# Message phase on the Tensor Engine: row-tiled factor products split into a straight and a crossed half, with half of a force step issued between them

A Trainium2 kernel in raw Bass, reviewed for correctness before it was run.

## The reference

~~~python
import numpy as np
import jax
import jax.numpy as jnp
def _softmax(x, axis=-1):
    return jax.nn.softmax(x, axis=axis)
def _gelu(x):
    return jax.nn.gelu(x, approximate=True)
def _silu(x):
    return jax.nn.silu(x)
def _sigmoid(x):
    return jax.nn.sigmoid(x)
def _layernorm(x, axis=-1, eps=1e-05):
    m = jnp.mean(x, axis=axis, keepdims=True)
    v = jnp.var(x, axis=axis, keepdims=True)
    return (x - m) / jnp.sqrt(v + eps)
def _scatter_add(tgt, idx, src, axis=0):
    return tgt.at[idx].add(src)
def _segment_sum(src, seg, n):
    return jax.ops.segment_sum(src, seg, n)
kernel_name = 'mk_hybrid_d1_jaxref_r8_ecb210'
def setup_inputs(seed: int=0):
    np.random.seed(seed)
    _w = jnp.asarray
    def _L0_attn_a_setup():
        import jax, jax.numpy as jnp
        import numpy as np
        import math
        HEADS = 16
        LN_EPS = 1e-05
        def _layernorm(x, w, b):
            mu = jnp.mean(x, axis=-1, keepdims=True)
            var = jnp.mean((x - mu) ** 2, axis=-1, keepdims=True)
            return (x - mu) * jax.lax.rsqrt(var + LN_EPS) * w + b
        key = jax.random.key(seed)
        ks = jax.random.split(key, 8)
        b, t, e = (2, 256, 128)
        s = e // HEADS
        sc = 1.0 / math.sqrt(e)
        inp = {'x': jax.random.normal(ks[0], (b, t, e), dtype=jnp.float32), 'Wk': jax.random.normal(ks[1], (e, e), dtype=jnp.float32) * sc, 'Wq': jax.random.normal(ks[2], (e, e), dtype=jnp.float32) * sc, 'Wv': jax.random.normal(ks[3], (e, e), dtype=jnp.float32) * sc, 'Wo': jax.random.normal(ks[4], (e, e), dtype=jnp.float32) * sc, 'bo': jnp.zeros((e,), dtype=jnp.float32), 'kln_w': jnp.ones((s,), dtype=jnp.float32), 'kln_b': jnp.zeros((s,), dtype=jnp.float32), 'qln_w': jnp.ones((s,), dtype=jnp.float32), 'qln_b': jnp.zeros((s,), dtype=jnp.float32)}
        return inp
    _L0_attn_a_in = _L0_attn_a_setup()
    def _L0_attn_b_setup():
        import jax, jax.numpy as jnp
        import numpy as np
        BSZ, SEQ, DZ = (4, 256, 128)
        C, R = (16, 64)
        SCALE = 0.03125
        REG_H = 1.0
        key = jax.random.key(seed)
        k1, k2, k3 = jax.random.split(key, 3)
        qz = jax.random.normal(k1, (BSZ, SEQ, DZ), dtype=jnp.float32)
        ternary_factor_u = jax.random.normal(k2, (C * R, DZ), dtype=jnp.float32) * 0.02
        ternary_factor_v = jax.random.normal(k3, (C * R, DZ), dtype=jnp.float32) * 0.02
        return {'qz': qz, 'ternary_factor_u': ternary_factor_u, 'ternary_factor_v': ternary_factor_v}
    _L0_attn_b_in = _L0_attn_b_setup()
    def _L0_ffn_setup():
        import jax, jax.numpy as jnp
        import numpy as np
        HIDDEN = 128
        INTER = 512
        NUM_EXPERTS = 8
        TOP_K = 2
        EPS = 1e-05
        def _layer_norm(x, g, b):
            m = jnp.mean(x, axis=-1, keepdims=True)
            v = jnp.mean(jnp.square(x - m), axis=-1, keepdims=True)
            return (x - m) * jax.lax.rsqrt(v + EPS) * g + b
        key = jax.random.key(seed)
        ks = jax.random.split(key, 8)
        s = 0.02
        return {'x': jax.random.normal(ks[0], (4, 256, HIDDEN), dtype=jnp.float32), 'ln1_g': jnp.ones((HIDDEN,), jnp.float32), 'ln1_b': jnp.zeros((HIDDEN,), jnp.float32), 'attn_w': jax.random.normal(ks[1], (HIDDEN, HIDDEN), jnp.float32) * s, 'ln2_g': jnp.ones((HIDDEN,), jnp.float32), 'ln2_b': jnp.zeros((HIDDEN,), jnp.float32), 'gate_w': jax.random.normal(ks[2], (NUM_EXPERTS, HIDDEN), jnp.float32) * s, 'gate_proj': jax.random.normal(ks[3], (NUM_EXPERTS, INTER, HIDDEN), jnp.float32) * s, 'up_proj': jax.random.normal(ks[4], (NUM_EXPERTS, INTER, HIDDEN), jnp.float32) * s, 'down_proj': jax.random.normal(ks[5], (NUM_EXPERTS, HIDDEN, INTER), jnp.float32) * s}
    _L0_ffn_in = _L0_ffn_setup()
    _d = {'L0_attn_a_x': _L0_attn_a_in['x'], 'L0_attn_a_Wk': _L0_attn_a_in['Wk'], 'L0_attn_a_Wq': _L0_attn_a_in['Wq'], 'L0_attn_a_Wv': _L0_attn_a_in['Wv'], 'L0_attn_a_Wo': _L0_attn_a_in['Wo'], 'L0_attn_a_bo': _L0_attn_a_in['bo'], 'L0_attn_a_kln_w': _L0_attn_a_in['kln_w'], 'L0_attn_a_kln_b': _L0_attn_a_in['kln_b'], 'L0_attn_a_qln_w': _L0_attn_a_in['qln_w'], 'L0_attn_a_qln_b': _L0_attn_a_in['qln_b'], 'L0_attn_b_ternary_factor_u': _L0_attn_b_in['ternary_factor_u'], 'L0_attn_b_ternary_factor_v': _L0_attn_b_in['ternary_factor_v'], 'L0_ffn_ln1_g': _L0_ffn_in['ln1_g'], 'L0_ffn_ln1_b': _L0_ffn_in['ln1_b'], 'L0_ffn_attn_w': _L0_ffn_in['attn_w'], 'L0_ffn_ln2_g': _L0_ffn_in['ln2_g'], 'L0_ffn_ln2_b': _L0_ffn_in['ln2_b'], 'L0_ffn_gate_w': _L0_ffn_in['gate_w'], 'L0_ffn_gate_proj': _L0_ffn_in['gate_proj'], 'L0_ffn_up_proj': _L0_ffn_in['up_proj'], 'L0_ffn_down_proj': _L0_ffn_in['down_proj']}
    _x0 = _d['L0_attn_a_x']
    _d['L0_attn_a_x'] = jax.random.normal(jax.random.fold_in(jax.random.key(seed), 1), (4, 1024, 128), dtype=_x0.dtype)
    del _x0
    return _d
def reference(L0_attn_a_x, L0_attn_a_Wk, L0_attn_a_Wq, L0_attn_a_Wv, L0_attn_a_Wo, L0_attn_a_bo, L0_attn_a_kln_w, L0_attn_a_kln_b, L0_attn_a_qln_w, L0_attn_a_qln_b, L0_attn_b_ternary_factor_u, L0_attn_b_ternary_factor_v, L0_ffn_ln1_g, L0_ffn_ln1_b, L0_ffn_attn_w, L0_ffn_ln2_g, L0_ffn_ln2_b, L0_ffn_gate_w, L0_ffn_gate_proj, L0_ffn_up_proj, L0_ffn_down_proj):
    def _L0_attn_a_ref(x, Wk, Wq, Wv, Wo, bo, kln_w, kln_b, qln_w, qln_b):
        import jax, jax.numpy as jnp
        import numpy as np
        import math
        HEADS = 16
        LN_EPS = 1e-05
        def _layernorm(x, w, b):
            mu = jnp.mean(x, axis=-1, keepdims=True)
            var = jnp.mean((x - mu) ** 2, axis=-1, keepdims=True)
            return (x - mu) * jax.lax.rsqrt(var + LN_EPS) * w + b
        b, t, e = x.shape
        h = HEADS
        s = e // h
        scale = 1.0 / math.sqrt(s)
        k = (x @ Wk).reshape(b, t, h, s)
        q = (x @ Wq).reshape(b, t, h, s)
        v = (x @ Wv).reshape(b, t, h, s)
        k = _layernorm(k, kln_w, kln_b)
        q = _layernorm(q, qln_w, qln_b)
        dot = jnp.einsum('bqhs,bkhs->bhqk', q, k) * scale
        causal = jnp.tril(jnp.ones((t, t), dtype=bool))
        dot = jnp.where(causal, dot, -jnp.inf)
        attn = jax.nn.softmax(dot, axis=-1)
        out = jnp.einsum('bhqk,bkhs->bqhs', attn, v).reshape(b, t, e)
        return out @ Wo + bo
    def _L0_attn_b_ref(qz, ternary_factor_u, ternary_factor_v):
        import jax, jax.numpy as jnp
        import numpy as np
        BSZ, SEQ, DZ = (4, 256, 128)
        C, R = (16, 64)
        SCALE = 0.03125
        REG_H = 1.0
        bsz, seq_len, _ = qz.shape
        qz_u = qz @ ternary_factor_u.T * SCALE
        qz_v = qz @ ternary_factor_v.T * SCALE
        qz_u = qz_u.reshape(bsz, seq_len, C, R).transpose(0, 2, 1, 3)
        qz_v = qz_v.reshape(bsz, seq_len, C, R).transpose(0, 2, 1, 3)
        message_F = jnp.einsum('bcsr,bctr->bcst', qz_u, qz_v)
        qh = jax.nn.sigmoid(message_F / REG_H)
        qh_v1 = jnp.einsum('bcst,bctr->bcsr', qh, qz_v)
        qh_v2 = jnp.einsum('bcst,bcsr->bctr', qh, qz_u)
        qh_v1 = qh_v1.transpose(0, 2, 1, 3).reshape(bsz, seq_len, C * R)
        qh_v2 = qh_v2.transpose(0, 2, 1, 3).reshape(bsz, seq_len, C * R)
        message_G = (qh_v1 @ ternary_factor_u + qh_v2 @ ternary_factor_v) * SCALE
        return message_G
    def _L0_ffn_ref(x, ln1_g, ln1_b, attn_w, ln2_g, ln2_b, gate_w, gate_proj, up_proj, down_proj):
        import jax, jax.numpy as jnp
        import numpy as np
        HIDDEN = 128
        INTER = 512
        NUM_EXPERTS = 8
        TOP_K = 2
        EPS = 1e-05
        def _layer_norm(x, g, b):
            m = jnp.mean(x, axis=-1, keepdims=True)
            v = jnp.mean(jnp.square(x - m), axis=-1, keepdims=True)
            return (x - m) * jax.lax.rsqrt(v + EPS) * g + b
        B, S, H = x.shape
        h = x + jnp.einsum('bsh,oh->bso', _layer_norm(x, ln1_g, ln1_b), attn_w)
        t = _layer_norm(h, ln2_g, ln2_b).reshape(-1, H)
        T = t.shape[0]
        logits = jnp.einsum('th,eh->te', t, gate_w)
        top_vals, top_idx = jax.lax.top_k(logits, TOP_K)
        rw = jax.nn.softmax(top_vals, axis=-1)
        comb = jnp.zeros((T, NUM_EXPERTS), dtype=t.dtype)
        comb = comb.at[jnp.arange(T)[:, None], top_idx].add(rw)
        out = jnp.zeros_like(t)
        for e in range(NUM_EXPERTS):
            g = jnp.einsum('th,ih->ti', t, gate_proj[e])
            u = jnp.einsum('th,ih->ti', t, up_proj[e])
            oe = jnp.einsum('ti,hi->th', jax.nn.silu(g) * u, down_proj[e])
            out = out + comb[:, e:e + 1] * oe
        return h + out.reshape(B, S, H)
    x = L0_attn_a_x
    x = x + _L0_attn_a_ref(_layernorm(x, axis=-1), L0_attn_a_Wk, L0_attn_a_Wq, L0_attn_a_Wv, L0_attn_a_Wo, L0_attn_a_bo, L0_attn_a_kln_w, L0_attn_a_kln_b, L0_attn_a_qln_w, L0_attn_a_qln_b)
    x = x + _L0_ffn_ref(_layernorm(x, axis=-1), L0_ffn_ln1_g, L0_ffn_ln1_b, L0_ffn_attn_w, L0_ffn_ln2_g, L0_ffn_ln2_b, L0_ffn_gate_w, L0_ffn_gate_proj, L0_ffn_up_proj, L0_ffn_down_proj)
    x = x + _L0_attn_b_ref(_layernorm(x, axis=-1), L0_attn_b_ternary_factor_u, L0_attn_b_ternary_factor_v)
    x = x + _L0_ffn_ref(_layernorm(x, axis=-1), L0_ffn_ln1_g, L0_ffn_ln1_b, L0_ffn_attn_w, L0_ffn_ln2_g, L0_ffn_ln2_b, L0_ffn_gate_w, L0_ffn_gate_proj, L0_ffn_up_proj, L0_ffn_down_proj)
    return x
_drawn_inputs = setup_inputs
def setup_inputs(seed=0):
    import zlib
    import numpy as np
    out = dict(_drawn_inputs(seed))
    spreads = {'L0_attn_a_bo': (0.0, 0.1),
     'L0_attn_a_kln_w': (1.0, 0.6),
     'L0_attn_a_kln_b': (0.0, 0.8),
     'L0_attn_a_qln_w': (1.0, 0.6),
     'L0_attn_a_qln_b': (0.0, 0.677),
     'L0_ffn_ln1_g': (1.0, 0.2),
     'L0_ffn_ln1_b': (0.0, 0.417),
     'L0_ffn_ln2_g': (1.0, 0.6),
     'L0_ffn_ln2_b': (0.0, 0.8)}
    factors = {'L0_attn_b_ternary_factor_u': 8.0,
     'L0_attn_b_ternary_factor_v': 8.0,
     'L0_ffn_gate_w': 8.0,
     'L0_ffn_gate_proj': 8.0,
     'L0_ffn_up_proj': 8.0,
     'L0_ffn_down_proj': 8.0}
    for name, (base, spread) in spreads.items():
        noise = np.random.default_rng([zlib.crc32(name.encode()), seed]).standard_normal(out[name].shape)
        drawn = base * np.exp(spread * noise) if base else spread * noise
        out[name] = jnp.asarray(drawn.astype(out[name].dtype))
    for name, factor in factors.items():
        out[name] = (out[name] * factor).astype(out[name].dtype)
    return out
~~~

## The kernel before

This version failed with a data race:

~~~text
PsumBankConflict: PSUM bank conflict (core 0): PE WRITE(m_unit1) and the earlier PE WRITE(m_unit1) both use PSUM bank 7, partitions 0-31, and nothing orders them: the earlier instruction is PE instruction #4578 and engine PE is only synchronized with PE instructions through #4576. PSUM collision: two Tensor Engine matmuls from different row tiles (stationary operands at SBUF partitions 64 and 0, tiling mode 64x128) write the same PSUM bank quadrant (partitions 0-127 and 0-127) without ordering. The PE array runs different row tiles of one tiling mode concurrently; on trn2 this is NRT error 1004 (PSUM_COLLISION) at 4 or more fp32 columns per matmul and silently wrong sums at 1-2 columns. Order the two with a semaphore wait, or put them on different banks. (neuron-cc's scheduler fences such pairs, in a pass concourse does not run; Tile serializes the accesses to each PSUM bank.)
Prior Instruction I-19592 :  PE Matmult out=[dt.float32@m_unit1_set:[[512, 128], [1, 512]]] in=[dt.float32r@m_zT_hi_set+66048:[[1024, 64], [1, 512]], dt.float32r@m_w_lo0_set+8192:[[128, 64], [1, 128]]] start_tensor_calc=True stop_tensor_calc=False tile_size=(64, 128) tile_position=(64, 0) 
Current Instruction I-19593 :  PE Matmult out=[dt.float32@m_unit1_set:[[512, 128], [1, 512]]] in=[dt.float32r@m_zT_hi_set+512:[[1024, 64], [1, 512]], dt.float32r@m_w_lo0_set:[[128, 64], [1, 128]]] start_tensor_calc=False stop_tensor_calc=False tile_size=(64, 128) tile_position=(0, 0) 
~~~

Parts that the change does not touch are left out, as marked.

~~~python
from contextlib import ExitStack
import concourse.bass as bass
from concourse import mybir
F32 = mybir.dt.float32
F32R = mybir.dt.float32r
BF16 = mybir.dt.bfloat16
U32 = mybir.dt.uint32
I32 = mybir.dt.int32
ALU = mybir.AluOpType
ACT = mybir.ActivationFunctionType
AX = mybir.AxisListType
P = 128
BATCH, SEQ, DIM = 4, 1024, 128
TILES = SEQ // P
ALL = BATCH * TILES
HALF = 512
EPS = 1e-5
HEADS, HD = 16, 8
GROUP = 4
GROUPS = HEADS // GROUP
STACK = P // GROUP
MASKED = -1e30
CH, RANK = 16, 64
MSG_SCALE = 0.03125
EXPERTS, INTER = 8, 512
BLOCKS = INTER // P
UNITS = EXPERTS * BLOCKS
GTOK = 4
TOP = 2
UNROLL = 8
HALVES = 2
FULL_NB = TOP * ALL // HALVES - (EXPERTS - 1)
HALF_NB = TOP * ALL // HALVES + EXPERTS - 1
NB = TOP * ALL + EXPERTS - 1
RING = 4
SCATTERS = 10
RESULTS = 26
GOES = 32
ROW = DIM + 2
DUMP = TOP * ALL * P
CLEARED = range(0, NB, RING)
HEAD_COLS = DIM + 2 * EXPERTS
ZONES = 3
EARLY_SENDS = 32
# ... lines 45 to 66 left out
MOMENT_LINKS = 6
# ... lines 68 to 98 left out
def setup_phase(nc, d, k):
    with ExitStack() as ctx, ExitStack() as phase:
        def sb(name, shape, dt=F32):
            return ctx.enter_context(nc.sbuf_tensor(name, shape, dt))
        sems = []
        def sem(name):
            sems.append(ctx.enter_context(nc.semaphore(name)))
# ... lines 106 to 110 left out
        vec_rows = ctx.enter_context(nc.psum_tensor("vec_rows", [P, HALF], F32))
        small_turned = ctx.enter_context(nc.psum_tensor("small_turned", [P, HALF], F32))
        row_numbers = ctx.enter_context(nc.psum_tensor("row_numbers", [P, HALF], F32))
# ... lines 114 to 124 left out
        gate_ps, weight_ps = (ctx.enter_context(nc.psum_tensor(n, [P, HALF], F32)) for n in ("gate_ps", "weight_ps"))
# ... lines 126 to 261 left out
def attention_phase(nc, d, k):
    RINGS = 6
    HALVES_OF = 2
    HALF_T = TILES // HALVES_OF
    SCORE_UNITS, MAX_UNITS = 38, 39
    UNITS_AHEAD = 3 + TILES + 4 + MAX_UNITS + 2
    UNITS_BEFORE = UNITS_AHEAD + SCORE_UNITS + MAX_UNITS + 4 + 1 + 2
    UNITS_BATCH = GROUPS * (SCORE_UNITS + MAX_UNITS + 4 + 2 + 2) + 2 + TILES + 2 + 2
    EARLY = ALL // HALVES
    EARLY_GROUPS = EARLY // GTOK
    ROUTE = EARLY * EXPERTS
    COLS = GTOK * DIM
    STEPS = ((0, 3), (3, 6), (6, 9), (9, 12), (12, 14), (14, 16))
    STEP_TILES = 3
    HEAD_STAGES, EARLY_UNITS = 5, 12
    with ExitStack() as ctx, ExitStack() as phase:
        def sb(name, shape, dt=F32):
            return ctx.enter_context(nc.sbuf_tensor(name, shape, dt))
        sems = []
        def sem(name):
            sems.append(ctx.enter_context(nc.semaphore(name)))
# ... lines 283 to 286 left out
        SQUARES, SCALES = 2 * TILES * HEADS * HD, 2 * TILES * HEADS
# ... lines 288 to 305 left out
        OPENING_TILES = (range(0, 2), range(2, 4), range(4, 8))
# ... lines 307 to 327 left out
        banks = [ctx.enter_context(nc.psum_tensor(f"a_bank{i}", [P, HALF], F32)) for i in range(RINGS)]
        o_acc = ctx.enter_context(nc.psum_tensor("a_o_acc", [P, SEQ], F32))
# ... lines 330 to 365 left out
        SCORES, MAXES = list(score_units()), list(max_units())
        assert len(SCORES) == SCORE_UNITS and len(MAXES) == MAX_UNITS
        LAST_OF = [max(i for i, s in enumerate(SCORES) if s[0] == j) for j in range(TILES)]
        DIAGONAL = {max(i for i, s in enumerate(SCORES) if s[0] == j and s[3] == j * P): j for j in range(TILES)}
        FIRST_HIGH = min(i for i, s in enumerate(SCORES) if s[3] == HALF)
        MAXES_LOW = sum(1 for m in MAXES if m[0] < HALF_T)
        WEIGHED_AFTER = {LAST_OF[1]: (0,), LAST_OF[2]: (1,), LAST_OF[3]: (2,), LAST_OF[4]: (3,), LAST_OF[6]: (4, 5)}
        WEIGHED_LATE = (6, 7)
        MOVED = {4: HALF}
# ... lines 375 to 377 left out
        PLACE = (1, 3, 5, 7, 9, 11, 13, 15, 16, 17, 19, 21, 22, 23, 24, 26, 28, 30, 32, 34, 35, 36, 36, 37)
        HEAD_AT = {(0, 12): 0, (0, 20): 1, (0, 28): 2, (1, 4): 3, (1, 13): 4, (1, 22): 5}
        ONCE_AT = {(0, 0): ("half_moments", 0), (0, 5): ("half_dev", 0), (0, 8): ("half_scales", 0), (1, 33): ("second_moments", 0),
# ... lines 381 to 383 left out
        SENT_AT = [(3, i) for i in range(9, SCORE_UNITS, 2)] + [(4, i) for i in range(0, SCORE_UNITS, 2)]
# ... lines 385 to 463 left out
        def stage_of(b, g):
            G = GROUPS * b + g - (GROUPS * BATCH - HEAD_STAGES)
# ... lines 466 to 542 left out
        def _(pe):
# ... lines 544 to 558 left out
            def project(u, t, z_made=()):
                out = u.next()
                u.wait_empty(pe, *z_made)
                pe.matmul(out[:, 0:3 * DIM], zT[:, t * P:(t + 1) * P], k["w_qkv"][:, :], start=True, stop=True).then_inc(unit_full, 1)
            def turn_keys(u, nb, g, n):
                pe.wait_ge(stack_ready, GROUPS * nb + g + 1)
# ... lines 565 to 590 left out
            def weigh(u, b, g, j, made):
                G = GROUPS * b + g
# ... lines 593 to 711 left out
        def _(act):
# ... lines 713 to 721 left out
            def empty_z(u, tiles):
                src = u.next()
                u.wait_full(act)
                act.copy(zT[:, tiles[0] * P:(tiles[-1] + 1) * P], src[:, 0:len(tiles) * P]).then_inc(u.free(), 1)
            def projected(u, t):
                src = u.next()
# ... lines 728 to 834 left out
        def _(pool):
# ... lines 836 to 894 left out
            def group(u, b, g, prev, prep, follows, projects=()):
                G = GROUPS * b + g
# ... lines 897 to 1267 left out
def moe_phase(nc, d, k, name, first_time, out_dram=None):
    GROUPS_ALL = ALL // GTOK
    HALF_GROUPS = GROUPS_ALL // HALVES
    COLS = GTOK * DIM
    DOWNS = EXPERTS
    CHUNKS = 3 * EXPERTS
    RAWS = 12
    FACTOR_PARTS = CH * DIM // HALF
    HALF_TILES = ALL // HALVES
    FLAT = HALF_TILES * EXPERTS
    SENT = TOP * HALF_TILES
    SEND_FROM, SCATTER_FROM, EACH = 4, 20, 2
    PAIRS = GTOK // 2
    AHEAD, TURNS = 2, 3
    GROUPS_BEFORE = HALF_GROUPS
    BACK_AFTER, ADDS_FROM, ADDS_PAIR = HALF_NB + 12, HALF_NB + 7, 3
    with ExitStack() as ctx, ExitStack() as phase:
        def sb(n, shape, dt=F32):
            return ctx.enter_context(nc.sbuf_tensor(f"{name}_{n}", shape, dt))
        sems = []
        def sem(n):
            sems.append(ctx.enter_context(nc.semaphore(f"{name}_{n}")))
            return sems[-1]
        def pair(n):
            return [ctx.enter_context(nc.psum_tensor(f"{name}_{n}{i}", [P, HALF], F32)) for i in range(2)]
        LAST = ALL - TILES
# ... lines 1294 to 1334 left out
        t_turn, y_ps = (ctx.enter_context(nc.psum_tensor(f"{name}_{n}", [P, HALF], F32)) for n in ("t_turn", "y_ps"))
# ... lines 1336 to 1363 left out
        PIECES = 2
        PIECE = UNITS * P // PIECES
        KEPT = UNITS * P // HALF
# ... lines 1367 to 1387 left out
        def _(sp):
# ... lines 1389 to 1419 left out
            if first_time:
                for rows, src in ((slice(0, RANK), "u"), (slice(RANK, P), "v")):
                    sp.dma_start(factors[rows], d[src].rearrange("(c r) z -> r c z", r=RANK)).then_inc(factors_in, 16)
            sp.wait_ge(sent[0], 16 * SENT)
            for n in range(UNROLL):
# ... lines 1425 to 1578 left out
        def _(act):
# ... lines 1580 to 1597 left out
            def weight_high(c):
# ... lines 1599 to 1602 left out
                else:
                    act.copy(w_hi[mat][:, cols], out[c % 2][:, :]).then_inc(weight_hi, 1)
            def head(a):
                mine = groups(a)
# ... lines 1607 to 1708 left out
        def _(dve):
# ... lines 1710 to 1720 left out
            def weight_low(c):
                e, mat, cols = chunk(c)
                dve.wait_ge(weight_hi, c + 1)
                dve.tensor_tensor(w_lo[mat][:, cols], out[c % 2][:, :], w_hi[mat][:, cols].bitcast(F32), ALU.subtract).then_inc(weight_free, 1)
            def head(a):
                for i, g in enumerate(groups(a)):
# ... lines 1727 to 1801 left out
            def blocks_of(a, counts):
# ... lines 1803 to 1819 left out
                while reach < made:
                    dve.tensor_copy(dst[:, 0:reach], src[:, 0:reach])
                    link(dve.tensor_tensor(dst[:, reach:], src[:, reach:], src[:, 0:made - reach], ALU.add))
                    src, dst, reach = dst, flat_reach[dst is flat_reach[0]], 2 * reach
                return src
            def placed(a, upto):
# ... lines 1826 to 1962 left out
def message_phase(nc, k):
    PAIRS = TILES // 2
    SIDE = TILES // 2
    MOVES = 16
    LAST_BY_DVE = ((0, 0), (1, 1))
    LAST_BY_ACT = ((2, 2), (3, 3), (3, 0), (3, 1))
    LAST_MOVED = [[(i, j) for i in (2 * a, 2 * a + 1) for j in range(4) if (i, j) not in LAST_BY_DVE + LAST_BY_ACT] for a in range(2)]
    CHANNELS = BATCH * CH
    LATE = ALL // HALVES
    GROUPS_LATE = (ALL - LATE) // GTOK
    ADDING = {(0, 0): 0, (0, 1): 1, (0, CH - 1): 2, (1, 0): 3}
    EARLY = ALL // HALVES
    EARLY_GROUPS = EARLY // GTOK
    COLS = GTOK * DIM
    ROUTED = BATCH // HALVES
    STEPS = ((0, 3), (3, 6), (6, 9), (9, 12), (12, 14), (14, 16))
    SCALED_AT, STEPS_FROM, SECOND_AT, KEPT_FROM = 2, 4, 11, 13
    COUNT_AT, SENT_FROM, SENDS_EACH = 2, 4, 3
    with ExitStack() as ctx, ExitStack() as phase:
        def sb(n, shape, dt=F32):
            return ctx.enter_context(nc.sbuf_tensor(f"m_{n}", shape, dt))
        sems = []
        def sem(n):
            sems.append(ctx.enter_context(nc.semaphore(f"m_{n}")))
            return sems[-1]
        def ps(n, width):
            return ctx.enter_context(nc.psum_tensor(f"m_{n}", [P, width], F32))
        mean, spread, work, dev, rstd = (sb(n, [P, ALL]) for n in ("mean", "spread", "work", "dev", "rstd"))
        swapped_uv = sb("swapped_uv", [P, CH * DIM])
        z = sb("z", [P, TILES, DIM])
        zT_hi, zT_lo = sb("zT_hi", [P, SEQ], F32R), sb("zT_lo", [P, SEQ], F32R)
        w_hi, w_lo = ([sb(f"{n}{i}", [P, P], F32R) for i in range(2)] for n in ("w_hi", "w_lo"))
        uv32 = sb("uv32", [P, SEQ])
        own, swapped_uv_st = ([sb(f"{n}{i}", [P, 2, SEQ], F32R) for i in range(2)] for n in ("own", "swap"))
        (own_hi, own_lo), (swap_hi, swap_lo) = ([[t[:, a, :] for t in both] for a in range(2)] for both in (own, swapped_uv_st))
        tok = [sb(f"tok{i}", [P, 2, TILES, RANK]) for i in range(2)]
        sig = [[sb(f"sig{i}{s}", [P, SEQ]) for s in range(2)] for i in range(2)]
        turned = [sb(f"turned{g}", [P, 4, 4, 8, STACK]) for g in range(2)]
# ... lines 2001 to 2009 left out
        ROUTE = EARLY * EXPERTS
# ... lines 2011 to 2028 left out
        v2_ps, v1_ps = ps("v2_ps", HALF), ps("v1_ps", HALF)
        unit = [ps(f"unit{i}", HALF) for i in range(2)]
        link_sem, var_ready, dev_ready, z_ready, z_full, zT_high, zT_ready = (
            sem(n) for n in ("link", "var_ready", "dev_ready", "z_ready", "z_full", "zT_high", "zT_ready"))
        w_high, w_ready, uv_full, uv_taken, lo_ready, tok_full, targets_tok_taken = (
            sem(n) for n in ("w_high", "w_ready", "uv_full", "uv_taken", "lo_ready", "tok_full", "targets_tok_taken"))
        sources_tok_taken = sem("sources_tok_taken")
        f_full, sig_ready, p2_done, turn_ready, p1_done = (
            sem(n) for n in ("f_full", "sig_ready", "p2_done", "turn_ready", "p1_done"))
        v2_taken, v1_taken, fin_w_ready, fin_full, msg_added, msg_full, x_added = (
            sem(n) for n in ("v2_taken", "v1_taken", "fin_w_ready", "fin_full", "msg_added", "msg_full", "x_added"))
# ... lines 2040 to 2042 left out
        half_stats, half_var, half_dev, half_scaled = (sem(n) for n in ("half_stats", "half_var", "half_dev", "half_scaled"))
        plain_part, plain_done, early_summed, rows_kept = (sem(n) for n in ("plain_part", "plain_done", "early_summed", "rows_kept"))
        head_normed, head_turned, head_normT_ready, head_product, head_taken, head_stats = (
            sem(n) for n in ("head_normed", "head_turned", "head_normT_ready", "head_product", "head_taken", "head_stats"))
        second_var, second_dev, second_scaled = (sem(n) for n in ("second_var", "second_dev", "second_scaled"))
        chosen_ready, counts_full, counts_taken, places_ready = (
            sem(n) for n in ("chosen_ready", "counts_full", "counts_taken", "places_ready"))
        landed = [sem(f"landed{i}") for i in range(2)]
        scattered = k["scattered", "f1"]
        sems.extend(scattered)
        sems.extend(k["sent", "f1"])
        swapped = [sem(f"swapped{i}") for i in range(2)]
        high_swapped = sem("high_swapped")
        left_full, left_ready = sem("left_full"), sem("left_ready")
        shuffled = [sem(f"shuffled{g}") for g in range(2)]
        last_moved, last_kept = ([sem(f"{n}{a}") for a in range(2)] for n in ("last_moved", "last_kept"))
        block = phase.enter_context(nc.Block())
        def permuted(tile, h):
            return tile.rearrange("p (s q a) -> p q s a", s=TILES, a=STACK)[:, 2 * h:2 * h + 2, :, :]
        def natural(tile):
            return tile.rearrange("p (q s a) -> p q s a", q=2, a=STACK)
        def tile_of(tile, st):
            return tile[:, st * P:(st + 1) * P]
        def channels(eng, body):
            for b in range(BATCH):
                if b >= ROUTED:
                    for c in range(CH):
                        body(b, c, b * CH + c, c % 2)
                    continue
                for c in range(2):
                    body(b, c, b * CH + c, c)
                with eng.Fori(1, CH // 2 - 1) as cc:
                    for p in range(2):
                        body(b, 2 * cc + p, b * CH + 2 * cc + p, p)
                for c in (CH - 2, CH - 1):
                    body(b, c, b * CH + c, c % 2)
        def first(n):
            return isinstance(n, int) and n == 0
        def final(n):
            return isinstance(n, int) and n == CHANNELS - 1
        def at(c, number):
            return isinstance(c, int) and c == number
        def turned_step(b, c):
            return c - STEPS_FROM if b == ROUTED and STEPS_FROM <= c < STEPS_FROM + len(STEPS) else None
# ... lines 2087 to 2093 left out
        def _(sp):
            for to, of in ((slice(0, RANK), slice(RANK, P)), (slice(RANK, P), slice(0, RANK))):
                sp.dma_start(swapped_uv[to, :], k["uv"][of, :]).then_inc(factors_swapped, 16)
            def swap(m, p):
                sp.wait_ge(lo_ready, m + 1)
                dst, src = swap_lo[p], own_lo[p]
                sp.dma_start(dst[0:RANK, :].bitcast(F32), src[RANK:P, :].bitcast(F32)).then_inc(swapped[p], 16)
                sp.dma_start(dst[RANK:P, HALF:SEQ].bitcast(F32), src[0:RANK, HALF:SEQ].bitcast(F32)).then_inc(swapped[p], 16)
            def shuffle(n, g, first_move, moves):
                for move in range(first_move, moves):
# ... lines 2104 to 2120 left out
            def body(b, c, n, p):
                if b == 0 and at(c, CH - 2):
                    sp.wait_ge(token_done, 2 * GTOK)
                    for g in range(2, GROUPS_LATE):
                        bring_back(g)
                sp.wait_ge(turn_ready, 8 * n + 4)
                shuffle(n, 0, 0, 6)
                if not final(n):
                    swap(n + 1, 1 - p)
                shuffle(n, 0, 6, MOVES)
                sp.wait_ge(turn_ready, 8 * n + 8)
                if final(n):
                    shuffle_last()
                else:
                    shuffle(n, 1, 0, MOVES)
            channels(sp, body)
        @block.tensor
        def _(pe):
            def turn_z(b):
                for i in range(2):
                    if b:
                        pe.wait_ge(msg_added, 2 * (b * CH - 3) + i + 1)
                    pe.wait_ge(z_ready, 2 * b + i + 1)
                    for t in range(4):
                        mm = pe.transpose(unit[i][:, t * P:(t + 1) * P], z[:, 4 * i + t, :], k["ident"][:, :])
                    mm.then_inc(z_full, 1)
            def factors(m, p, b, c):
                pe.wait_ge(w_ready, m + 1)
                if at(c, 0):
                    pe.wait_ge(zT_ready, 2 * b + 2)
                if not (isinstance(m, int) and m < 3):
                    pe.wait_ge(msg_added, 2 * (m - 3) + 2)
                for w, zT in ((w_lo, zT_hi), (w_hi, zT_hi), (w_hi, zT_lo)):
                    for crossed in range(2):
                        for s in range(2):
                            i, rows = s ^ crossed, slice(s * RANK, (s + 1) * RANK)
                            start, stop = w is w_lo and not crossed, zT is zT_lo and bool(crossed)
                            mm = pe.matmul(unit[i][:, :], w[p][rows, :], zT[rows, i * HALF:(i + 1) * HALF], start=start, stop=stop)
                            if stop:
                                mm.then_inc(uv_full, 1)
            def head_turn(m, i):
                pe.wait_ge(uv_taken, 2 * m + 1)
                pe.wait_ge(head_normed, i + 1)
                for j in range(STEPS[i][1] - STEPS[i][0]):
                    mm = pe.transpose(unit[0][:, j * P:(j + 1) * P], head_norm[:, j * DIM:(j + 1) * DIM], k["ident"][:, :])
                mm.then_inc(head_turned, 1)
            def head_products(n, i):
                pe.wait_ge(msg_added, 2 * (n - 2) + 2)
                pe.wait_ge(head_normT_ready, i + 1)
                for j in range(STEPS[i][1] - STEPS[i][0]):
                    mm = pe.matmul(unit[1][:, j * HEAD_COLS:(j + 1) * HEAD_COLS], head_normT[:, j * P:(j + 1) * P], k["head_w"][:, :],
                                   start=True, stop=True)
                mm.then_inc(head_product, 1)
            def count(n):
                pe.wait_ge(msg_added, 2 * (n - 2) + 2)
                pe.wait_ge(chosen_ready, 1)
                flat = chosen.rearrange("p t e -> p (t e)")
                pe.matmul(unit[1][:, 0:ROUTE], k["below"][:, :], flat, start=True, stop=True)
                pe.matmul(unit[1][:, ROUTE:2 * ROUTE], k["ones"][:, :], flat, start=True, stop=True).then_inc(counts_full, 1)
            def by_token(m):
                pe.wait_ge(uv_taken, 2 * m + 2)
                for t in range(TILES):
                    for a in range(2):
                        rows = slice(a * RANK, (a + 1) * RANK)
                        to, part = unit[a][:, t * RANK:(t + 1) * RANK], tile_of(uv32[rows, :], t)
                        if t:
                            mm = pe.transpose(to, part, k["ident"][rows, rows])
                        else:
                            mm = pe.matmul(to, part, k["ident"][rows, rows], start=True, stop=True)
                        if t == TILES - 1:
                            mm.then_inc(tok_full, 1)
            def forces(n, j, p):
                if j == 0:
                    pe.wait_ge(swapped[p], 16 * (n - p) + 32)
                    pe.wait_ge(high_swapped, n + 1)
                if j % 2:
                    pe.wait_ge(sig_ready, 8 * n + 2 * j)
                for h in range(2):
                    if j % 2 == 0 and not (first(n) and j == 0):
                        if h == 0:
                            pe.wait_ge(left_ready, 2 * n + j // 2)
                        else:
                            pe.wait_ge(sig_ready, 8 * n + 2 * j)
                    cols = slice(h * HALF, (h + 1) * HALF)
                    for lhs, rhs, start, stop in ((0, 1, True, False), (1, 1, False, False), (1, 0, False, True)):
                        for s in range(2):
                            rows = slice(s * RANK, (s + 1) * RANK)
                            u, v = ((own_lo, own_hi), (swap_lo, swap_hi))[s][lhs][p], ((swap_lo, swap_hi), (own_lo, own_hi))[s][rhs][p]
                            mm = pe.matmul(f_ps[s][:, cols], tile_of(u[rows, :], j + s * SIDE), v[rows, cols], start=start, stop=stop)
                    if j % 2 and h == 0:
                        mm.then_inc(left_full, 1)
                mm.then_inc(f_full, 1)
            def onto_targets(n, j, p):
                if j == 0:
                    pe.wait_ge(targets_tok_taken, n + 1)
                    if not first(n):
                        pe.wait_ge(v2_taken, n)
                pe.wait_ge(sig_ready, 8 * n + 2 * j + 2)
                for s in range(2):
                    for h in range(2):
                        mm = pe.matmul(v2_ps[h * RANK:(h + 1) * RANK, :], tok[p][:, 0, j + s * SIDE, :],
                                       sig[j % 2][s][:, h * HALF:(h + 1) * HALF], start=(j == 0 and s == 0), stop=(j == PAIRS - 1 and s == 1))
                mm.then_inc(p2_done, 1)
            def onto_sources(n, g, p):
# ... lines 2225 to 2228 left out
                for jj in range(TILES):
                    for h in range(2):
                        mm = pe.matmul(v1_ps[h * RANK:(h + 1) * RANK, g * 2 * P:(g + 1) * 2 * P], tok[p][:, 1, jj, :],
                                       sigT[g][:, :, 2 * h:2 * h + 2, jj, :].rearrange("p i s a -> p s i a"), start=(jj == 0), stop=(jj == TILES - 1))
                mm.then_inc(p1_done, 1)
            def onto_last_sources(n, p):
                for a in range(2):
# ... lines 2236 to 2240 left out
                    for jj in range(TILES):
                        for h in range(2):
                            to = v1_ps[h * RANK:(h + 1) * RANK, 2 * P:4 * P].rearrange("r (s i a) -> r s i a", s=2, a=STACK)[:, :, mine, :]
                            mm = pe.matmul(to, tok[p][:, 1, jj, :],
                                           sigT[1][:, mine, 2 * h:2 * h + 2, jj, :].rearrange("p i s a -> p s i a"), start=(jj == 0), stop=(jj == TILES - 1))
                mm.then_inc(p1_done, 1)
            def message(n, emptied):
# ... lines 2248 to 2252 left out
                for part, w, src in ((0, fin_lo, v1T_hi), (0, fin_hi, v1T_hi), (0, fin_hi, v1T_lo),
                                     (1, fin_lo, v2T_hi), (1, fin_hi, v2T_hi), (1, fin_hi, v2T_lo)):
                    for s in range(2):
                        rows = slice(s * RANK, (s + 1) * RANK)
                        last = part == 1 and src is v2T_lo
                        mm = pe.matmul(unit[s][:, :], w[rows, part ^ s, :], src[rows, :], start=(part == 0 and w is fin_lo), stop=last)
                        if last:
                            mm.then_inc(fin_full, 1)
            def turn_message(b):
                pe.wait_ge(msg_added, 2 * (b + 1) * CH)
                for i in range(2):
                    if b + 1 < BATCH:
                        pe.wait_ge(uv_taken, 2 * ((b + 1) * CH + 2) + i + 1)
                    for t in range(4):
                        mm = pe.transpose(unit[i][:, t * P:(t + 1) * P], msgT[:, (4 * i + t) * P:(4 * i + t + 1) * P], k["ident"][:, :])
                    mm.then_inc(msg_full, 1)
            turn_z(0)
            factors(0, 0, 0, 0)
            by_token(0)
            def body(b, c, n, p):
                turned, taken = turned_step(b, c), taken_step(b, c)
                forces(n, 0, p)
                if not first(n):
                    onto_targets(n - 1, 2, 1 - p)
                    onto_targets(n - 1, 3, 1 - p)
                    if at(c, CH - 1) and b + 1 < BATCH:
                        turn_z(b + 1)
                    if taken is not None:
                        head_products(n, taken)
                    if sent_at(b, c, COUNT_AT):
                        count(n)
                    onto_sources(n - 1, 0, 1 - p)
                forces(n, 1, p)
                if taken is not None:
                    pe.wait_ge(head_taken, 2 * taken + 2)
                if sent_at(b, c, COUNT_AT):
                    pe.wait_ge(counts_taken, 1)
                if not final(n):
                    factors(n + 1, 1 - p, b + (1 if at(c, CH - 1) else 0), (c + 1) % CH if isinstance(c, int) else c + 1)
                forces(n, 2, p)
                onto_targets(n, 0, p)
                onto_targets(n, 1, p)
                if turned is not None:
                    head_turn(n + 1, turned)
                if not first(n):
                    onto_sources(n - 1, 1, 1 - p)
                if turned is not None:
                    pe.wait_ge(head_normT_ready, turned + 1)
                if at(c, 1) and b:
                    turn_message(b - 1)
                    pe.wait_ge(x_added, 2 * b)
                if not final(n):
                    by_token(n + 1)
                forces(n, 3, p)
                if not first(n):
                    if final(n):
                        message(n - 1, [(msg_added, 2 * (n - 2) + 2)])
                    else:
# ... lines 2311 to 2319 left out
        def _(act):
# ... lines 2321 to 2324 left out
            def high_z(b):
                for i in range(2):
                    act.wait_ge(z_full, 2 * b + i + 1)
                    act.copy(permuted(zT_hi[:, :], i), natural(unit[i][:, :])).then_inc(zT_high, 1)
            def empty_factors(m, p):
                if not first(m):
                    act.wait_ge(lo_ready, m)
                for i in range(2):
                    cols = slice(i * HALF, (i + 1) * HALF)
                    act.wait_ge(uv_full, 2 * m + 2)
                    act.copy(uv32[:, cols], unit[i][:, :])
                    act.copy(own_hi[p][:, cols], unit[i][:, :]).then_inc(uv_taken, 1)
            def empty_sources_tokens(m, p):
                act.wait_ge(tok_full, 2 * m + 2)
                act.copy(tok[p][:, 1, :, :].rearrange("p t r -> p (t r)"), unit[1][:, :]).then_inc(sources_tok_taken, 1)
            def swap_high(m, p):
                act.wait_ge(uv_taken, 2 * m + 2)
                act.copy(swap_hi[p][0:RANK, :], uv32[RANK:P, :])
                act.copy(swap_hi[p][RANK:P, HALF:SEQ], uv32[0:RANK, HALF:SEQ]).then_inc(high_swapped, 1)
            def halved_sigmoids(n, j):
                if not (first(n) and j == 1):
                    act.wait_ge(p2_done, 4 * n + j - 1)
                    act.wait_ge(turn_ready, 8 * n + 2 * j - 2)
                for h in range(2):
# ... lines 2349 to 2351 left out
                    else:
                        act.wait_ge(f_full, 4 * n + j + 1)
                    for s in range(2):
                        ins = act.activation(sig[1][s][:, cols], f_ps[s][:, cols], ACT.Sigmoid)
# ... lines 2356 to 2359 left out
            def sigmoids(n, j):
                act.wait_ge(f_full, 4 * n + j + 1)
                if not (first(n) and j < 2):
                    act.wait_ge(p2_done, 4 * n + j - 1)
# ... lines 2364 to 2384 left out
            def head_turned_rows(i):
# ... lines 2386 to 2388 left out
                cols = slice(0, (STEPS[i][1] - STEPS[i][0]) * P)
                act.activation(head_normT[:, cols], unit[0][:, cols], ACT.Identity, bias=k["ident"][:, P - 1:P],
                               scale=k["below"][:, P - 1:P]).then_inc(head_normT_ready, 1)
            def keep_rows(i):
# ... lines 2393 to 2401 left out
            def body(b, c, n, p):
                turned = turned_step(b, c)
                if b == 1 and at(c, CH - 2):
                    deviation(1)
                sigmoids(n, 0)
                if not first(n):
                    high_targets(n - 1)
                    if at(c, CH - 1) and b + 1 < BATCH:
                        high_z(b + 1)
                    high_sources(n - 1, 0)
                if routed_at(b, c, SCALED_AT + 1):
                    act.wait_ge(half_var, 1)
                    half_deviations(act, k, 0).then_inc(half_dev, 1)
                if turned is not None:
                    head_rows(turned)
                if routed_at(b, c, SECOND_AT + 1):
                    act.wait_ge(second_var, 1)
                    act.activation(rstd2[:, :], spread2[:, :], ACT.Sqrt).then_inc(second_dev, 1)
                if isinstance(c, int) and 0 <= (b - ROUTED) * CH + c - KEPT_FROM < EARLY // 2:
                    keep_rows((b - ROUTED) * CH + c - KEPT_FROM)
                halved_sigmoids(n, 1)
                if not final(n):
                    empty_factors(n + 1, 1 - p)
                sigmoids(n, 2)
                if turned is not None:
                    head_turned_rows(turned)
                if not final(n):
                    swap_high(n + 1, 1 - p)
                if not first(n):
                    high_sources(n - 1, 1)
                if not final(n):
                    empty_sources_tokens(n + 1, 1 - p)
                halved_sigmoids(n, 3)
# ... lines 2435 to 2443 left out
        def _(pool):
# ... lines 2445 to 2483 left out
            def body(b, c, n, p):
                if not first(n):
                    message_weights(n - 1, (c - 1) % CH if isinstance(c, int) else c - 1)
                if not final(n):
                    low_factors(n + 1, 1 - p)
                if b == ROUTED and STEPS_FROM <= c < STEPS_FROM + EARLY_GROUPS:
# ... lines 2490 to 2495 left out
            channels(pool, body)
            message_weights(CHANNELS - 1, CH - 1)
        @block.vector
        def _(dve):
# ... lines 2500 to 2536 left out
            def low_z(b):
                for i in range(2):
                    dve.wait_ge(zT_high, 2 * b + i + 1)
                    dve.tensor_tensor(permuted(zT_lo[:, :], i), natural(unit[i][:, :]), permuted(zT_hi[:, :].bitcast(F32), i),
                                      ALU.subtract).then_inc(zT_ready, 1)
            def weights(m, c, p):
                if not (isinstance(m, int) and m < 2):
                    dve.wait_ge(uv_full, 2 * m - 2)
                src = k["uvT"][:, ds(c * P, P)]
                dve.tensor_scalar(w_hi[p][:, :], src, 1.0, None, ALU.mult).then_inc(w_high, 1)
                dve.wait_ge(w_high, m + 1)
                dve.tensor_tensor(w_lo[p][:, :], src, w_hi[p][:, :].bitcast(F32), ALU.subtract).then_inc(w_ready, 1)
            def turn(n, j, s):
                g, q = j // 2, 2 * s + j % 2
# ... lines 2551 to 2561 left out
            def add_message(n, fresh):
                for i in range(2):
                    mine = msgT[:, :].rearrange("p (q s a) -> p s q a", q=4, a=STACK)[:, i * SIDE:(i + 1) * SIDE, :, :]
                    more = unit[i][:, :].rearrange("p (s q a) -> p s q a", s=SIDE, a=STACK)
                    dve.wait_ge(fin_full, 2 * n + i + 1)
                    if fresh:
# ... lines 2568 to 2572 left out
            def add_to_x(b):
                for i in range(2):
                    dve.wait_ge(msg_full, 2 * b + i + 1)
                    x4 = k["x"][:, b * TILES * DIM + i * HALF:b * TILES * DIM + (i + 1) * HALF]
                    dve.tensor_tensor(x4, x4, unit[i][:, :], ALU.add).then_inc(x_added, 1)
                if b == BATCH - 1:
                    return
# ... lines 2580 to 2684 left out
            def empty_targets_tokens(m, p):
                dve.wait_ge(tok_full, 2 * m + 2)
                dve.tensor_copy(tok[p][:, 0, :, :].rearrange("p t r -> p (t r)"), unit[0][:, :]).then_inc(targets_tok_taken, 1)
            normalise(0)
            for m in range(2):
# ... lines 2690 to 2773 left out
def hybrid_kernel(nc, d, out):
    def allocate(ctx, k, shapes):
        for name, (shape, dt) in shapes.items():
            k[name] = ctx.enter_context(nc.sbuf_tensor(name, shape, dt))
    k = {"back_rows": nc.dram_tensor("back_rows", (DUMP + RING * TOP * P, DIM), F32, kind="Internal").ap()}
    k["weights"] = [nc.dram_tensor(f"weights_{n}", (P, UNITS * P), F32 if n == "down" else F32R, kind="Internal").ap()
                    for n in ("gate_hi", "up_hi", "gate_lo", "up_lo", "down")]
    for name in ("f1", "f2"):
        k["sent_rows", name] = nc.dram_tensor(f"{name}_sent_rows", (NB * P, ROW), F32, kind="Internal").ap()
    with ExitStack() as whole:
        for name in ("f1", "f2"):
            k["sent", name] = [whole.enter_context(nc.semaphore(f"{name}_sent{i}")) for i in range(HALVES)]
            k["scattered", name] = [whole.enter_context(nc.semaphore(f"{name}_scattered{i}")) for i in range(SCATTERS)]
# ... lines 2787 to 2818 left out
_INS = {'x': 'L0_attn_a_x', 'Wk': 'L0_attn_a_Wk', 'Wq': 'L0_attn_a_Wq', 'Wv': 'L0_attn_a_Wv', 'Wo': 'L0_attn_a_Wo',
# ... lines 2820 to 2824 left out
def kernel(**inputs):
# ... lines 2826 to 2831 left out
    for short, name in _INS.items():
        a = _np.ascontiguousarray(inputs[name])
        arrays[f"in_{name}_dram"] = a
        aps[short] = nc.dram_tensor(f"in_{name}_dram", a.shape, _mybir.dt.from_np(a.dtype), kind="ExternalInput").ap()
    out = nc.dram_tensor("out_0_dram", (BATCH, SEQ, DIM), F32, kind="ExternalOutput").ap()
# ... lines 2837 to 2840 left out
~~~

## The change

The factor products contract over two 64-row tiles, so each `unit` bank collects partial sums from both row tiles. The change first issues the straight products, where row tile s writes bank s, then waits on a new semaphore `straight_done`, then issues the crossed products, where row tile s writes the other bank. The two row tiles can still run side by side inside each half, but never meet in one bank. To fill the wait, the left half of `forces(n, 2, p)` is issued between the two halves and the right half after them.

~~~diff
--- before.py
+++ after.py
@@ -2051,8 +2051,9 @@
         scattered = k["scattered", "f1"]
         sems.extend(scattered)
         sems.extend(k["sent", "f1"])
         swapped = [sem(f"swapped{i}") for i in range(2)]
+        straight_done = sem("straight_done")
         high_swapped = sem("high_swapped")
         left_full, left_ready = sem("left_full"), sem("left_ready")
         shuffled = [sem(f"shuffled{g}") for g in range(2)]
         last_moved, last_kept = ([sem(f"{n}{a}") for a in range(2)] for n in ("last_moved", "last_kept"))
@@ -2143,22 +2144,26 @@
                     pe.wait_ge(z_ready, 2 * b + i + 1)
                     for t in range(4):
                         mm = pe.transpose(unit[i][:, t * P:(t + 1) * P], z[:, 4 * i + t, :], k["ident"][:, :])
                     mm.then_inc(z_full, 1)
-            def factors(m, p, b, c):
+            def factor_products(p, crossed, signal):
+                for w, zT in ((w_lo, zT_hi), (w_hi, zT_hi), (w_hi, zT_lo)):
+                    start, stop = not crossed and w is w_lo, bool(crossed) and zT is zT_lo
+                    for s in range(2):
+                        i, rows = s ^ crossed, slice(s * RANK, (s + 1) * RANK)
+                        mm = pe.matmul(unit[i][:, :], w[p][rows, :], zT[rows, i * HALF:(i + 1) * HALF], start=start, stop=stop)
+                        if zT is zT_lo:
+                            mm.then_inc(signal, 1)
+            def factors_straight(m, p, b, c):
                 pe.wait_ge(w_ready, m + 1)
                 if at(c, 0):
                     pe.wait_ge(zT_ready, 2 * b + 2)
                 if not (isinstance(m, int) and m < 3):
                     pe.wait_ge(msg_added, 2 * (m - 3) + 2)
-                for w, zT in ((w_lo, zT_hi), (w_hi, zT_hi), (w_hi, zT_lo)):
-                    for crossed in range(2):
-                        for s in range(2):
-                            i, rows = s ^ crossed, slice(s * RANK, (s + 1) * RANK)
-                            start, stop = w is w_lo and not crossed, zT is zT_lo and bool(crossed)
-                            mm = pe.matmul(unit[i][:, :], w[p][rows, :], zT[rows, i * HALF:(i + 1) * HALF], start=start, stop=stop)
-                            if stop:
-                                mm.then_inc(uv_full, 1)
+                factor_products(p, 0, straight_done)
+            def factors_crossed(m, p):
+                pe.wait_ge(straight_done, 2 * m + 2)
+                factor_products(p, 1, uv_full)
             def head_turn(m, i):
                 pe.wait_ge(uv_taken, 2 * m + 1)
                 pe.wait_ge(head_normed, i + 1)
                 for j in range(STEPS[i][1] - STEPS[i][0]):
@@ -2188,15 +2193,15 @@
                         else:
                             mm = pe.matmul(to, part, k["ident"][rows, rows], start=True, stop=True)
                         if t == TILES - 1:
                             mm.then_inc(tok_full, 1)
-            def forces(n, j, p):
+            def forces(n, j, p, *only):
                 if j == 0:
                     pe.wait_ge(swapped[p], 16 * (n - p) + 32)
                     pe.wait_ge(high_swapped, n + 1)
                 if j % 2:
                     pe.wait_ge(sig_ready, 8 * n + 2 * j)
-                for h in range(2):
+                for h in only or range(2):
                     if j % 2 == 0 and not (first(n) and j == 0):
                         if h == 0:
                             pe.wait_ge(left_ready, 2 * n + j // 2)
                         else:
@@ -2208,9 +2213,10 @@
                             u, v = ((own_lo, own_hi), (swap_lo, swap_hi))[s][lhs][p], ((swap_lo, swap_hi), (own_lo, own_hi))[s][rhs][p]
                             mm = pe.matmul(f_ps[s][:, cols], tile_of(u[rows, :], j + s * SIDE), v[rows, cols], start=start, stop=stop)
                     if j % 2 and h == 0:
                         mm.then_inc(left_full, 1)
-                mm.then_inc(f_full, 1)
+                if h == 1:
+                    mm.then_inc(f_full, 1)
             def onto_targets(n, j, p):
                 if j == 0:
                     pe.wait_ge(targets_tok_taken, n + 1)
                     if not first(n):
@@ -2266,9 +2272,10 @@
                     for t in range(4):
                         mm = pe.transpose(unit[i][:, t * P:(t + 1) * P], msgT[:, (4 * i + t) * P:(4 * i + t + 1) * P], k["ident"][:, :])
                     mm.then_inc(msg_full, 1)
             turn_z(0)
-            factors(0, 0, 0, 0)
+            factors_straight(0, 0, 0, 0)
+            factors_crossed(0, 0)
             by_token(0)
             def body(b, c, n, p):
                 turned, taken = turned_step(b, c), taken_step(b, c)
                 forces(n, 0, p)
@@ -2287,10 +2294,13 @@
                     pe.wait_ge(head_taken, 2 * taken + 2)
                 if sent_at(b, c, COUNT_AT):
                     pe.wait_ge(counts_taken, 1)
                 if not final(n):
-                    factors(n + 1, 1 - p, b + (1 if at(c, CH - 1) else 0), (c + 1) % CH if isinstance(c, int) else c + 1)
-                forces(n, 2, p)
+                    factors_straight(n + 1, 1 - p, b + (1 if at(c, CH - 1) else 0), (c + 1) % CH if isinstance(c, int) else c + 1)
+                forces(n, 2, p, 0)
+                if not final(n):
+                    factors_crossed(n + 1, 1 - p)
+                forces(n, 2, p, 1)
                 onto_targets(n, 0, p)
                 onto_targets(n, 1, p)
                 if turned is not None:
                     head_turn(n + 1, turned)
~~~

## The check

The check is the build for the chip, then a run in the instruction-level simulator with its race detector on. The run must end, and the outputs must be finite and agree with the reference within bounds. The ways it can end:

A. it passes
B. a data race: two accesses to the same memory (SBUF, PSUM or DRAM) that nothing orders, a PSUM bank conflict among them
C. a semaphore race: a wait that different increments can meet, or an increment or clear that is not ordered with a wait and can change what the wait sees
D. deadlock or hang: instructions wait on each other for ever, whether the build finds the cycle, the simulator stops, or the run times out
E. NaN or inf turns up in an output or on the way
F. wrong values: finite, but they differ from the reference by more than the check allows
G. a read of memory that was never written or still holds another tile's data, or an access out of bounds
H. the build refuses the kernel: no space, an operand or instruction that the hardware rules do not allow, or a check of the builder such as low-precision accumulation
I. the chip stops the program with an error

## The review, before the run

**Row tiles against the `unit` banks.** In `factor_products`, `i = s ^ crossed`. With `crossed=0`, rows 0-63 write only `unit[0]` and rows 64-127 only `unit[1]`. With `crossed=1` the banks swap. Inside one half, each bank sees a single row tile. Within one channel's factor products, the only change of tile in a bank is from straight to crossed, and `pe.wait_ge(straight_done, 2 * m + 2)` stands there. This is the pair named in the old report.

**Counts on `straight_done`.** Each call increments on the two `zT_lo` matmuls, so after channel m the value is 2m+2, exactly the wait. The next increment comes from `factors_straight(m+1)`, which the same engine issues after that wait. No other increment can meet it. The first call gives 2 against a wait of 2. Inside `Fori`, m is an expression, as in `by_token`. The last value is 2·64 = 128. The semaphore is made with `sem(...)`, so it joins `sems` with the others.

**Accumulation.** `start` is true only for straight `w_lo`, once per bank and over all 128 partitions. `stop` is true only for crossed `zT_lo`. The matmuls between the halves write `f_ps`, so nothing clears the written-bits of `unit`. Each bank still receives six products, rows i then rows 1-i, with columns `i * HALF` on both sides.

**`uv_full`.** It still rises twice per channel, on the last crossed matmuls. `empty_factors` waits for 2m+2 before reading either bank, so the crossed order (`unit[1]` first) does no harm. `weights(m)` waits for 2m-2, which is both products of channel m-2. The straight reads of `w` come earlier on the engine and were already waited for.

**Neighbours in the banks.**
- Before straight: `msg_added` at 2(m-3)+2, `zT_ready` at channel 0, and `head_taken` or `counts_taken` where those products ran.
- After crossed: `head_turn` and `by_token` wait on `uv_taken`, which follows ACT's wait on `uv_full`.
- `by_token` and `message` keep row tile s in `unit[s]`, and `forces` keeps it in `f_ps[s]`.

**Split `forces`.** With `only=(0,)` the loop runs h=0, waits `left_ready` at 2n+1, and `if h == 1` withholds `f_full`. With `only=(1,)` it waits `sig_ready` at 8n+4 and increments once. Full calls end at h=1. `f_full` therefore stays at four per channel. `left_full` is raised only for odd j, which is never split.

**Deadlock.** This is the place that deserves the least trust: the crossed half now sits behind `left_ready` 2n+1. ACT's `body` runs `halved_sigmoids(n, 1)` before `empty_factors(n + 1, ...)`, so ACT does not need `uv_full` of n+1 first. `halved_sigmoids(n, 1)` needs `p2_done` 4n, met by the targets issued at the start of body n, and `turn_ready` 8n, which belongs to channel n-1. It also needs `left_full` and `f_full` from `forces(n, 1, p)`, issued earlier. The other visible reader of `uv_full` is `weights`. The loop that primes it covers two channels and there are two buffers, so body n should prepare n+2 and wait for 2n+2, already reached in body n-1. That call is in an omitted part, so this step is inferred.

**Buffers used again.** `own_hi[1 - p]` is overwritten after `uv_full` of n+1, which follows `forces(n, 1)` and so all forces of n-1. `zT_hi` is rewritten only after `turn_z`, issued after the previous channel's crossed products. Both orders survive the split.

**Build and numerics.** No shape, dtype or tile position changes. One more semaphore is small beside the 256 on the core, of which some are reserved; the visible names are below that. The fp32 sum only changes its order of addition.

The old run stopped at the first factor products, so later code of this version is unproven by it. The other visible row-tiled writers pass the same bank test.

Chances: A 86%, B 5%, C 1%, D 3%, E 0.5%, F 2.5%, G 0.5%, H 1%, I 0.5%.

Forecast: A

## The result

The version failed with a data race.

~~~text
PsumBankConflict: PSUM bank conflict (core 0): PE WRITE(m_unit0) and the earlier DVE READ(m_unit0) both use PSUM bank 6, partitions 0-31, and nothing orders them: the earlier instruction is DVE instruction #1687 and engine PE is only synchronized with DVE instructions through #1686. Two engines may not access one 2048-byte PSUM bank within the same 32-partition quadrant at the same time, reads included and whether or not their bytes overlap (here partitions 0-127 on DVE and 0-127 on PE): the bank is one single-ported RAM per partition and the hardware does not arbitrate. On trn2 the NEFF runs to completion and NRT reports TRAINIUM_NC_ERROR_TYPE_PSUM_COLLISION (NRT_EXEC_COMPLETED_WITH_ERR, code 1004), a colliding read can return corrupted data and a colliding Activation or DVE write is mostly dropped; measured for every pairing of a PE write, an Activation read or write and a DVE read or write in one block, clean across quadrants and across banks. Order the two with a semaphore wait, or put them on different banks. (neuron-cc's scheduler fences such pairs, in a pass concourse does not run; Tile serializes the accesses to each PSUM bank.)
Prior Instruction I-30160 : DVE TensorCopy wait:S[m_tok_full]>=2 out=[dt.float32@m_tok0_set:[[1024, 128], [1, 512]]] in=[dt.float32@m_unit0_set:[[512, 128], [1, 512]]]  update:S[m_targets_tok_taken]++1
Current Instruction I-19649 :  PE Matmult wait:S[m_w_ready]>=2 out=[dt.float32@m_unit0_set:[[512, 128], [1, 512]]] in=[dt.float32r@m_zT_hi_set:[[1024, 64], [1, 512]], dt.float32r@m_w_lo1_set:[[128, 64], [1, 128]]] start_tensor_calc=True stop_tensor_calc=False tile_size=(64, 128) tile_position=(0, 0) 
~~~

## The repair

A later version passed the same check. Against the failing version:

~~~diff
--- before.py
+++ after.py
@@ -2153,18 +2153,21 @@
                         mm = pe.matmul(unit[i][:, :], w[p][rows, :], zT[rows, i * HALF:(i + 1) * HALF], start=start, stop=stop)
                         if zT is zT_lo:
                             mm.then_inc(signal, 1)
             def factors_straight(m, p, b, c):
                 pe.wait_ge(w_ready, m + 1)
                 if at(c, 0):
                     pe.wait_ge(zT_ready, 2 * b + 2)
                 if not (isinstance(m, int) and m < 3):
                     pe.wait_ge(msg_added, 2 * (m - 3) + 2)
+                elif m:
+                    pe.wait_ge(targets_tok_taken, m)
+                    pe.wait_ge(sources_tok_taken, m)
                 factor_products(p, 0, straight_done)
             def factors_crossed(m, p):
                 pe.wait_ge(straight_done, 2 * m + 2)
                 factor_products(p, 1, uv_full)
             def head_turn(m, i):
                 pe.wait_ge(uv_taken, 2 * m + 1)
                 pe.wait_ge(head_normed, i + 1)
                 for j in range(STEPS[i][1] - STEPS[i][0]):
                     mm = pe.transpose(unit[0][:, j * P:(j + 1) * P], head_norm[:, j * DIM:(j + 1) * DIM], k["ident"][:, :])
~~~

## Why

**The fault.** `factors_straight(1, ...)` overwrites `unit[0]` while nothing says that the Vector Engine has finished reading the tokens of channel 0 out of it.

Tensor Engine order at the start:
1. `by_token(0)` turns channel 0's `uv32` into both `unit` banks and raises `tok_full` twice.
2. `forces(0, 0)` waits for `swapped[0]` at 32 and `high_swapped` at 1. Its `left_ready` and `sig_ready` waits are skipped by `not (first(n) and j == 0)`.
3. `forces(0, 1)` waits for `sig_ready` at 2.
4. `factors_straight(1, ...)` follows. With m=1 it waits for `w_ready` at 2. `at(c, 0)` is false because c is 1. `if not (isinstance(m, int) and m < 3)` is false, so there is no `msg_added` wait.
5. Its first matmul writes all of `unit[0]` with `start=True`.

On the Vector Engine, `empty_targets_tokens(0)` waits for `tok_full` at 2, copies `unit[0]` into `tok0`, and raises `targets_tok_taken` to 1. The first Tensor Engine wait on that semaphore is `pe.wait_ge(targets_tok_taken, n + 1)` in `onto_targets(0, 0, p)`, which comes after step 5.

The report shows this pair: a TensorCopy with `S[m_tok_full]>=2` into `m_tok0_set`, and a matmul with `S[m_w_ready]>=2`, `m_w_lo1_set` and `start_tensor_calc=True`. The Tensor Engine is synchronized through Vector instruction #1686, and the copy is #1687.

**Where it came from.** The change did not create this gap. The former `factors(1, ...)` stood at the same place after `forces(n, 1, p)`, with the same three waits. The earlier run stopped on `m_w_lo0`, in a pattern that every `factors` call contained, so it ended before m=1. The new run reached m=1, so m=0 passed without a report of two row tiles meeting in one bank.

**The repair.** The `elif m:` branch runs only for m=1 and m=2, the calls that the `m < 3` guard left without a `msg_added` wait. At m=0 there are no earlier tokens. `pe.wait_ge(targets_tok_taken, m)` is met only after the copy of channel m-1 is complete, so the write is ordered after the read. This is a cure: it adds the missing order between reader and writer. At m=1 the wait printed in front of the copy is `tok_full` at 2, raised earlier by `by_token(0)`; the order of the Vector program is left out, and the later run reached its end.

`pe.wait_ge(sources_tok_taken, m)` does the same for the ACT read of `unit[1]`. The report names only `unit0`, the first bank written. `sig_ready`, met through ACT's sigmoids, may already have ordered that ACT read; the needed lines are not printed, so whether this wait was required is not settled. Nor is it settled whether m=2 would have failed by itself. The two waits were not run apart.

From m=3 on, the `msg_added` wait stands. Whether it covers the token reads depends on what `message` waits for and on the order of the Vector program, and both are in lines left out. The later version's pass is the evidence there.

That pass, with the split of factors and forces unchanged, also shows that the split needed no further correction to pass this check.

## On a chip

Yes, if the copy were late enough to overlap the matmul or follow it: the Trainium skill's PSUM page says that two engines accessing one bank and quadrant at once raise PSUM_COLLISION (status 1004) and that the colliding read mostly returns wrong data. A still later copy would take factor products as tokens, by the code's own overwrite. Whether real timing ever brings the two together is not shown; the wait for `sig_ready` at 2 stands between them and may usually give the copy time.

## The review in hindsight

The review forecast A and gave the true letter B 5%. The step that went wrong is "Before straight: `msg_added` at 2(m-3)+2, `zT_ready` at channel 0, and `head_taken` or `counts_taken` where those products ran." It lists the waits as if one always applied. At m=1 none of them does: `m < 3` drops the first, `at(c, 0)` the second, and the routed products stand under `if not first(n)`, which body 0 skips.

The next line, "`head_turn` and `by_token` wait on `uv_taken`", checks that the banks are read before `by_token` writes them, and stops there. The readers of what `by_token` writes were printed: `empty_targets_tokens` reads `unit[0]` and raises `targets_tok_taken`. The only printed Tensor Engine wait on it is in `onto_targets` at j=0, which `body` calls after `factors_straight`. Asking what holds the m=1 write back until that read is done would have led to the gap, since no printed wait does.

The closing remark, "later code of this version is unproven by it", was right but was answered only with a bank test on row tiles, which says nothing of another engine's read. The least trust went to a deadlock that did not occur. The row-tile and split-`forces` findings agree with the later pass.

## What to carry to other kernels

When a wait is guarded away for the first trips, as with `m < 3`, list the bank's last reader for each of those trips and find another wait that covers it. A PSUM bank quadrant shared by several uses needs an order from every reader to the next writer on another engine, not only from each writer to its reader. A race report that stops the run, as both did here, names one conflict, so after repairing it, check the code beyond that point as if it had never run, unchanged lines included.
